# A change to a kernel

A Trainium2 kernel in raw Bass. Each change is traced through the code before it is run; then its result is given, and at the end why.

## The inputs

From the reference program:

~~~python
kernel_name = 'mk_cond_resid_d2_seqx_r2_c85c95'
~~~

The reference program's inputs, by name, type and shape:

~~~text
x: float32 [8, 512, 512]
cond_1024: float32 [8, 512]
L0_cond_base_layer: float32 [512, 512]
L0_cond_w1: float32 [512, 512]
L0_cond_b1: float32 [512]
L0_cond_w2: float32 [512, 8192]
L0_cond_b2: float32 [8192]
L0_cond_ln_g: float32 [512]
L0_cond_ln_b: float32 [512]
L1_cond_router_W: float32 [1024, 8]
L1_cond_router_bias: float32 [8]
L1_cond_w1: float32 [512, 1024]
L1_cond_w3: float32 [512, 1024]
L1_cond_w2: float32 [1024, 512]
L1_cond_W1e: float32 [8, 512, 512]
L1_cond_W2e: float32 [8, 512, 512]
~~~

## The kernel

This version passes the check below. Parts that the changes do not touch are left out, as marked.

~~~python
from contextlib import ExitStack
import concourse.bass as bass
from concourse import mybir
ALU = mybir.AluOpType
ACT = mybir.ActivationFunctionType
F32 = mybir.dt.float32
F32R = mybir.dt.float32r
I32 = mybir.dt.int32
U32 = mybir.dt.uint32
AX = mybir.AxisListType.X
ds = bass.ds
P = 128
TOPK = 2
# ... lines 14 to 20 stand in the diff
    NB, T, D = x.shape
    KC = D // P
    TT = T // P
    HS = w1.shape[1]
    HC = HS // P
    E, _, HE = w1e.shape
    RK = cw2.shape[1] // (2 * D)
    N = NB * T
    NT = N // P
    REGION = N + P
    ROWS = E * REGION + P
    STACK = GROUPS[-1] + RK
# ... lines 33 to 39 stand in the diff
    assert NB == 8 and T == D == HE == CH and TT == KC == 4 and E == 8 and HS == 1024 and RK == 8
    xw_d = nc.dram_tensor("xw_d", (NB, 2, RK, D), F32, kind="Internal").ap()
    x1_d = nc.dram_tensor("x1_d", (N, D), F32, kind="Internal").ap()
    x1T_d = nc.dram_tensor("x1T_d", (P, NB, KC * T), F32, kind="Internal").ap()
    xs_d = nc.dram_tensor("xs_d", (ROWS, D), F32, kind="Internal").ap()
    tab_d = nc.dram_tensor("tab_d", (TAB, 8), I32, kind="Internal").ap()
    ys_d = nc.dram_tensor("ys_d", (PAIRS_MAX * 2 * P, D), F32, kind="Internal").ap()
    x_view = x.rearrange("b (t p) d -> p (b t) d", p=P)
    out_view = out.rearrange("b (t p) d -> p (b t) d", p=P)
    x1_view = x1_d.rearrange("(n p) d -> p n d", p=P)
    w1e_view = w1e.rearrange("e (k p) n -> p (e k) n", p=P)
    w2e_view = w2e.rearrange("e (k p) n -> p (e k) n", p=P)
    cw2_view = cw2.rearrange("(k p) n -> p k n", p=P)
    def row_bc(v, parts):
        return v.rearrange("(a n) -> a n", a=1).broadcast_to([parts, v.shape[0]])
    with ExitStack() as ctx:
        def sb(name, shape, dt=F32, where=ctx):
            return where.enter_context(nc.sbuf_tensor(name, shape, dt))
        def sem(name):
            return ctx.enter_context(nc.semaphore(name))
# ... lines 60 to 65 left out
        TX, TH, HP, YP = K[0], K[1], L, Rb
        w13h = sb("w13h", [P, 2, KC, HS], F32R)
        w13l = sb("w13l", [P, 2, KC, HS], F32R)
        w2h = sb("w2h", [P, HC, D], F32R)
        w2l = sb("w2l", [P, HC, D], F32R)
        ident = sb("ident", [P, P])
        upper = sb("upper", [P, P])
        ones = sb("ones", [P, P])
        zeros = sb("zeros", [P, P])
        iota8 = sb("iota8", [P, E])
        iotap = sb("iotap", [P, 1])
        tb = sb("tb", [P, NB, E])
        rbias = sb("rbias", [P, E])
        rwhl = sb("rwhl", [P, KC, 2 * E], F32R)
        pos_all = sb("pos_all", [P, NT * TOPK])
        ypos = sb("ypos", [P, NT * TOPK], I32)
        gate_all = sb("gate_all", [P, NT * TOPK])
        pos_fix = sb("pos_fix", [P, 2, TT * TOPK], I32)
# ... lines 84 to 90 stand in the diff
        x1h = sb("x1h", [P, KC, T], F32R, over1)
        x1l = sb("x1l", [P, KC, T], F32R, over1)
        over1.close()
        with ExitStack() as over1:
            xgh = sb("xgh", [P, KC, P], F32R, over1)
            xgl = sb("xgl", [P, KC, P], F32R, over1)
            hTh = sb("hTh", [P, KC, P], F32R, over1)
            hTl = sb("hTl", [P, KC, P], F32R, over1)
            hg = sb("hg", [P, HE], F32, over1)
            yo = sb("yo", [P, 2, D], F32, over1)
        over1 = ctx.enter_context(ExitStack())
        sb("over1_hold", [P, 2 * KC * T], F32, over1)
# ... lines 103 to 113 stand in the diff
                lnb = sb("lnb", [8, D], F32, z)
                cb1b = sb("cb1b", [8, D], F32, z)
                ae = sb("ae", [8, D], F32, z)
                hc_ = sb("hcond", [8, D], F32, z)
                actT = sb("actT", [P, 3, KC, 8], F32, z)
                stats = sb("stats", [8, 16], F32, z)
                rwr = sb("rwr", [P, 2 * KC, E], F32, z)
                tbs = sb("tbs", [8, NB, E], F32, z)
            xTh = sb("xTh", [P, KC, T], F32R, st)
            xTl = sb("xTl", [P, KC, T], F32R, st)
            layf = sb("layf", [P, 2, D], F32, st)
            layh = sb("layh", [P, KC, D], F32R, st)
            layl = sb("layl", [P, KC, D], F32R, st)
            stkr = sb("stkr", [STACK, 2, D], F32, st)
            stk = sb("stk", [STACK, 2, D], F32R, st)
            x1T = sb("x1T", [P, KC, T], F32, st)
            x1tok = sb("x1tok", [P, 2, TT, D], F32, st)
            rs = [sb(f"rs{i}", [P, TT, TOPK, E], F32, st) for i in range(4)]
            zT = sb("zT", [2 * E, T], F32, st)
            mx = sb("mx", [P, TT, E], F32, st)
            mk = sb("mk", [P, TT + 1, E], F32, st)
            mi = sb("mi", [P, TT, E], U32, st)
            sg = sb("sg", [P, TT * TOPK], F32, st)
            msk = sb("msk", [P, TT, TOPK, E], F32, st)
        slf = sb("slf", [P, 2, T])
        gTh = sb("gTh", [P, 2, T], F32R)
        gTl = sb("gTl", [P, 2, T], F32R)
        tw = sb("tw", [P, 12, E])
# ... lines 142 to 147 stand in the diff
            weh = sb("weh", [P, 2, 2 * WSL], F32R, st)
            wel = sb("wel", [P, 2, 2 * WSL], F32R, st)
        with ExitStack() as st:
            x1raw = sb("x1raw", [P, KC * T], F32, st)
            xres = sb("xres", [P, TT, D], F32, st)
# ... lines 153 to 159 stand in the diff
                  (("sp", nc.sync), ("pool", nc.gpsimd), ("dve", nc.vector), ("act", nc.scalar), ("pe", nc.tensor))}
        d0 = sem("d0")
        p0 = sem("p0")
        a0 = sem("a0")
        xw_ps = sem("xw_ps")
        xw_sb = sem("xw_sb")
        xwc_out = [sem(f"xwc_out{i}") for i in range(2)]
        wsh = sem("wsh")
        wsl = sem("wsl")
        x_in = [sem(f"x_in{c}") for c in range(KC)]
        stk_in = sem("stk_in")
        stk_hi = sem("stk_hi")
        stk_lo = sem("stk_lo")
        xt_ps = sem("xt_ps")
        xt_hi = sem("xt_hi")
        xt_lo = sem("xt_lo")
        lay_ps = sem("lay_ps")
        lay_f = sem("lay_f")
# ... lines 178 to 229 left out
        we_hi = sem("we_hi")
        we_lo = sem("we_lo")
        x1raw0_in = sem("x1raw0_in")
        x1raw_in = sem("x1raw_in")
        assert WSL == KC * T
        xres_in = sem("xres_in")
        xf_hi = sem("xf_hi")
        xf_lo = sem("xf_lo")
        pos_f = sem("pos_f")
        y_in = sem("y_in")
        gate_f = sem("gate_f")
        acc = sem("acc")
        comb = sem("comb")
        out_st = sem("out_st")
        block = ctx.enter_context(nc.Block())
        N_SMALL = 9
        AFTER = {2: (2, 3), 6: (4,), 9: (5,)}
        X_AFTER = {11: (0,), 12: (1,), 13: (2,), 14: (3,)}
# ... lines 248 to 253 stand in the diff
            alone(eng)
            return eng.value_load(tab_i[0:1, ds(at * 8 + col, 1)], min_val=lo, max_val=hi)
        def blocks(eng, body, done):
            for b in range(3):
                body(b, b % 2)
            with eng.Fori(1, (NB - 2) // 2) as i:
                body(i * 2 + 1, 1)
                body(i * 2 + 2, 0)
            body(NB - 1, 1)
            done()
        def tiles(eng, pairs, body):
            body(0)
            with eng.Fori(1, pairs) as j:
                body(j)
        def alone(eng):
            eng.sem_inc(waited[eng.engine], 1)
        def first(b):
            return isinstance(b, int) and b == 0
# ... lines 272 to 280 stand in the diff
            if h >= 2:
                eng.wait_ge(ffn.o_ps, b * (HC - 1) + (h - 1))
            elif not none:
                eng.wait_ge(*((ffn.o_ps, b * (HC - 1)) if h == 0 else (ffn.sum_ps, b * TT)))
        def ffn_act(act, ffn, b, none):
            for h in range(HC):
                n = b * HC + h
                act.wait_ge(ffn.u_ps, n + 1)
                if h >= 2 or not none:
                    act.wait_ge(ffn.g_lo, n - 1)
                nc.scalar.activation(slf[:, h % 2], U[h % 2][:], ACT.Silu).then_inc(ffn.silu, 1)
                act.wait_ge(ffn.g_f, n + 1)
                before(act, ffn, b, h, none)
                nc.scalar.copy(gTh[:, h % 2], slf[:, h % 2]).then_inc(ffn.g_hi, 1)
        def ffn_dve(dve, ffn, b, after={}):
            for h in range(HC):
                n = b * HC + h
                dve.wait_ge(ffn.silu, n + 1)
                dve.wait_ge(ffn.v_ps, n + 1)
                nc.vector.tensor_tensor(slf[:, h % 2], V[h % 2][:], slf[:, h % 2], ALU.mult).then_inc(ffn.g_f, 1)
                dve.wait_ge(ffn.g_hi, n + 1)
                nc.vector.tensor_tensor(gTl[:, h % 2], slf[:, h % 2], gTh[:, h % 2].bitcast(F32),
                                        ALU.subtract).then_inc(ffn.g_lo, 1)
                if h in after:
                    after[h]()
# ... lines 306 to 319 stand in the diff
                             ).then_inc(stk_in, 16)
        @block.sync
        def _(sp):
            for dst, src in ((craw[:], cond), (lng[:], row_bc(ln_g, 8)), (lnb[:], row_bc(ln_b, 8)),
                             (w1c[:], cw1.rearrange("(k p) n -> p k n", p=P)),
                             (cb1b[:], row_bc(cb1, 8)),
# ... lines 326 to 352 stand in the diff
            load_stack(sp, 0)
            def store_tok(b, slot):
                sp.wait_ge(tok_sb, b * TT + TT)
                sp.dma_start(x1_view[:, ds(b * TT, TT), :], x1tok[:, slot]).then_inc(x1_out[slot], 16)
            def body(b, slot):
                if not last(b):
# ... lines 359 to 364 stand in the diff
                    if not last(b):
# ... lines 366 to 371 stand in the diff
            def done():
                store_tok(NB - 1, 1)
                zero_src = zeros[:].unsqueeze(1).broadcast_to([P, KC, P])
                def zero_rows(row):
                    return xs_d[ds(row, P), :].rearrange("r (k c) -> r k c", k=KC)
                sp.wait_ge(consts, 8)
                sp.dma_start(zero_rows(E * REGION), zero_src).then_inc(pad_out, 16)
                for t in range(N * TOPK // P, 2 * PAIRS_MAX):
                    sp.dma_start(ys_d[t * P:(t + 1) * P, :].rearrange("r (k c) -> r k c", k=KC), zero_src).then_inc(pad_out, 16)
                sp.wait_ge(tabs, 1)
                sp.dma_start(tab_d, tabi[0:TAB]).then_inc(tab_out, 16)
                sp.wait_ge(tab_out, 16)
                sp.dma_start(tab_i[:], tab_d.rearrange("(a p) c -> a (p c)", a=1)).then_inc(tab_in, 16)
                sp.wait_ge(tab_in, 16)
                with sp.Fori(0, E) as e:
                    row = value(sp, PAD, e, E * REGION - P)
                    sp.dma_start(zero_rows(row), zero_src).then_inc(pad_out, 16)
                sp.wait_ge(pad_out, 16 * (E + 1 + 2 * PAIRS_MAX - N * TOPK // P))
# ... lines 390 to 440 left out
                fblock(b, False)
            fblock(NB - 2, True)
            sp.wait_ge(out_st, 16 * (NB - 1 + TT))
        @block.gpsimd
        def _(pool):
            nc.gpsimd.memset(ident[:], 0.0).then_inc(consts, 1)
            nc.gpsimd.memset(ones[:], 1.0).then_inc(consts, 1)
            pool.wait_ge(consts, 2)
            nc.gpsimd.affine_select(out=ident[:], in_=ident[:], compare_op=ALU.not_equal, fill=1.0, base=0,
                                    pattern=[[-1, P]], channel_multiplier=1).then_inc(consts, 1)
            nc.gpsimd.affine_select(out=upper[:], in_=ones[:], compare_op=ALU.is_gt, fill=0.0, base=0,
                                    pattern=[[1, P]], channel_multiplier=-1).then_inc(consts, 1)
            nc.gpsimd.iota(iota8[:], pattern=[[1, E]], base=0, channel_multiplier=0,
                           allow_small_or_imprecise_dtypes=True).then_inc(consts, 1)
            nc.gpsimd.iota(iotap[:], pattern=[[1, 1]], base=0, channel_multiplier=1,
                           allow_small_or_imprecise_dtypes=True).then_inc(consts, 1)
            nc.gpsimd.memset(zeros[:], 0.0).then_inc(consts, 1)
# ... lines 458 to 465 stand in the diff
                pool.wait_ge(tok_sb, b * TT + TT)
                alone(pool)
                for t in range(TT):
                    for k in range(TOPK):
                        c = t * TOPK + k
                        pool.indirect_dma_start(
                            out=xs_d, out_offset=bass.IndirectOffsetOnAxis(ap=pos_fix[:, slot, c:c + 1].bitcast(U32), axis=0),
                            in_=x1tok[:, slot, t, :], in_offset=None).then_inc(scat[slot], 16)
            def body(b, slot):
                for c in range(0, KC, 2 if last(b) else 1):
                    pool.wait_ge(x1_hi, b * KC + c + 1)
                    nc.gpsimd.tensor_tensor(x1l[:, c], x1T[:, c], x1h[:, c].bitcast(F32),
                                            ALU.subtract).then_inc(x1_lo, 1)
                if not first(b):
                    scatter(b - 1, 1 - slot)
            def done():
                scatter(NB - 1, (NB - 1) % 2)
# ... lines 483 to 489 left out
            def cut_expert(k):
# ... lines 491 to 494 left out
                for m, view in ((0, w1e_view), (1, w2e_view)):
                    raw = weraw[:].rearrange("p (k n) -> p k n", k=KC)
                    if not (first(k) and m == 0):
# ... lines 498 to 515 left out
                pool.wait_ge(y_out[s], pairs * 16)
            pool.wait_ge(y_ps, pairs * 2 + 1)
            alone(pool)
            def gather(b, m):
                nc.gpsimd.tensor_copy(pos_fix[:, 0], ypos[:, ds(b * (TT * TOPK), TT * TOPK)]).then_inc(pos_f, 1)
                pool.wait_ge(pos_f, m + 1)
                if not (isinstance(m, int) and m == 0):
                    pool.wait_ge(comb, m * TT)
                alone(pool)
                for c in range(TT * TOPK):
                    pool.indirect_dma_start(
                        out=yb[:, c, :], out_offset=None, in_=ys_d,
                        in_offset=bass.IndirectOffsetOnAxis(ap=pos_fix[:, 0, c:c + 1].bitcast(U32), axis=0)
                    ).then_inc(y_in, 16)
                pool.wait_ge(y_in, (m + 1) * (16 * TT * TOPK))
            gather(NB - 1, 0)
            with pool.Fori(0, NB - 1) as b:
                gather(b, b + 1)
# ... lines 534 to 551 stand in the diff
                    act.wait_ge(lay_ps, b * KC)
                nc.scalar.copy(stk[:], stkr[:]).then_inc(stk_hi, 1)
            def cut_xt(b, c):
                act.wait_ge(xt_ps, b * KC + c + 1)
                nc.scalar.copy(xTh[:, c], K[c % 2][:]).then_inc(xt_hi, 1)
            def cut_layer(b, c):
                act.wait_ge(lay_f, b * KC + c + 1)
                nc.scalar.copy(layh[:, c], layf[:, c % 2]).then_inc(lay_hi, 1)
            def exp_scores(b):
                act.wait_ge(z_sb, b + 1)
                nc.scalar.activation(rs[1][:, :, 0], rs[0][:, :, 0], ACT.Exp, scale=-1.0).then_inc(ez, 1)
            def keep_tok(b, slot, t):
                act.wait_ge(tok_ps, b * TT + t + 1)
                nc.scalar.copy(x1tok[:, slot, t], K[TOK_BANK[t]][:]).then_inc(tok_sb, 1)
            def keep_scores(b):
# ... lines 567 to 574 stand in the diff
                cut_xt(0, c)
                cut_layer(0, c)
# ... lines 577 to 589 stand in the diff
                    exp_scores(b - 1)
                    act.wait_ge(x1T_out, b * 16)
                    act.wait_ge(x1_lo, b * KC)
                if not last(b):
                    cut_xt(b + 1, 0)
                for c in range(KC):
                    act.wait_ge(main_ps, b * KC + c + 1)
                    nc.scalar.copy(x1T[:, c], M[c][:]).then_inc(x1_f, 1)
                if not last(b):
                    cut_xt(b + 1, 1)
                    cut_layer(b + 1, 0)
                    cut_layer(b + 1, 1)
                wait_slot(b, slot)
                for c in range(KC):
                    if c >= 2:
                        keep_tok(b, slot, c - 2)
# ... lines 606 to 611 stand in the diff
                    return
                act.wait_ge(scat[slot], half * (16 * TT * TOPK))
                act.wait_ge(x1_out[slot], half * 16)
            def done():
                keep_tok(NB - 1, 1, 2)
                keep_tok(NB - 1, 1, 3)
                keep_scores(NB - 1)
                exp_scores(NB - 1)
            blocks(act, body, done)
            ffn_act(act, S, 0, True)
            def cut_x(n):
                act.wait_ge(xg_ps, n)
                nc.scalar.copy(xgh[:].rearrange("p k n -> p (k n)"), TX[:]).then_inc(xg_hi, 1)
            def gelu(n):
                act.wait_ge(h_ps, n)
                nc.scalar.activation(hg[:], HP[:], ACT.Gelu).then_inc(h_g, 1)
            def cut_h(n):
                act.wait_ge(ht_ps, n)
                nc.scalar.copy(hTh[:].rearrange("p k n -> p (k n)"), TH[:]).then_inc(ht_hi, 1)
            act.wait_ge(S.g_lo, HC)
# ... lines 632 to 647 left out
            def fblock(b):
                if first(b):
                    act.wait_ge(x1raw0_in, 16)
                else:
                    act.wait_ge(x1raw_in, b * 16)
                    act.wait_ge(F.v_ps, b * HC)
                for c in range(KC):
                    nc.scalar.copy(x1h[:, c], x1raw[:, c * T:(c + 1) * T]).then_inc(xf_hi, 1)
                ffn_act(act, F, b, first(b))
# ... lines 657 to 659 left out
        def tables(dve):
# ... lines 661 to 665 left out
            tt, ts, red = nc.vector.tensor_tensor, nc.vector.tensor_scalar, nc.vector.tensor_reduce
# ... lines 667 to 680 left out
            link(tt(rows, rows, past, ALU.mult))
# ... lines 682 to 685 left out
            link(tt(t7, active, past, ALU.mult))
# ... lines 687 to 689 left out
            link(tt(tmp[1], tmp[1], tmp[2], ALU.min))
# ... lines 691 to 699 left out
            link(tt(t8, t8, nt, ALU.mult))
            link(red(col[FREE], t8, AX, ALU.add))
            link(tt(t9, ident[:, 0:E], run[:, 1, TT], ALU.mult))
# ... lines 703 to 708 left out
        def rows_in_ys(dve):
# ... lines 710 to 714 left out
            tt, ts = nc.vector.tensor_tensor, nc.vector.tensor_scalar
# ... lines 716 to 718 left out
            for e in range(1, E):
                link(ts(step[:], pos_all[:], float(e * REGION), t9[:, e - 1:e], ALU.is_ge, ALU.mult))
                link(tt(slots[:], slots[:], step[:], ALU.add))
            nc.vector.tensor_copy(ypos[:], slots[:]).then_inc(tabs, 1)
        def gate_weights(dve):
# ... lines 724 to 728 left out
            tt, ts = nc.vector.tensor_tensor, nc.vector.tensor_scalar
            gall = gate_all[:].rearrange("p (t k) -> p t k", k=TOPK)
            den, r = step[:, 0:NT], step[:, NT:2 * NT]
            c, h = slots[:, 0:NT], slots[:, NT:2 * NT]
            dve.wait_ge(tabs, 3)
            link(tt(den, gall[:, :, 0], gall[:, :, 1], ALU.add))
            link(ts(r, den, GATE_EPS, None, ALU.add))
            link(ts(c, den, GATE_EPS, None, ALU.is_gt))
            link(nc.vector.reciprocal(r, r))
            link(ts(h, c, -0.5 / 3, 0.5 / 3, ALU.mult, ALU.add))
            link(nc.vector.scalar_tensor_tensor(out=r, in0=r, scalar=1.0 / 3, in1=c, op0=ALU.mult, op1=ALU.mult))
            link(tt(gall, gall, r.unsqueeze(2).broadcast_to([P, NT, TOPK]), ALU.mult))
            link(tt(gall, gall, h.unsqueeze(2).broadcast_to([P, NT, TOPK]), ALU.add))
        @block.vector
        def _(dve):
            tt, ts = nc.vector.tensor_tensor, nc.vector.tensor_scalar
            n0 = [0]
            def link(ins):
                n0[0] += 1
                ins.then_inc(d0, 1)
# ... lines 749 to 755 stand in the diff
            link(nc.vector.bn_aggr(stats[:, 6:8], stats[:, 0:6]))
            link(ts(stats[:, 8:9], stats[:, 7:8], LN_EPS, None, ALU.add))
            assert n0[0] == D_VAR
            dve.wait_ge(a0, 1)
            link(nc.vector.reciprocal(stats[:, 10:11], stats[:, 9:10]))
            link(ts(ae[:], craw[:], stats[:, 6:7], stats[:, 10:11], ALU.subtract, ALU.mult))
            link(tt(ae[:], ae[:], lng[:], ALU.mult))
            link(tt(ae[:], ae[:], lnb[:], ALU.add))
            assert n0[0] == D_AE
            dve.wait_ge(p0, 1)
# ... lines 766 to 773 stand in the diff
            dve.wait_ge(p0, 4)
            link(nc.vector.tensor_copy(actT[:, 2].rearrange("p k b -> p (k b)"), K[0][:, 0:KC * 8]))
            assert n0[0] == D_HT
            dve.wait_ge(a0, 3)
            link(tt(rwhl[:, :, E:2 * E], rwr[:, 0:KC, :], rwhl[:, :, 0:E].bitcast(F32), ALU.subtract))
            dve.wait_ge(p0, 5)
            link(nc.vector.tensor_copy(stats[:, 8:16], Rb[0:8, 0:E]))
            dve.wait_ge(consts, 7)
            link(tt(tbs[:], ident[0:8, 0:NB].unsqueeze(2).broadcast_to([8, NB, E]),
                    stats[:, 8:16].unsqueeze(1).broadcast_to([8, NB, E]), ALU.mult))
            assert n0[0] == D_TBS
# ... lines 785 to 791 stand in the diff
                    dve.wait_ge(xwc_out[n % 2], 16 * (n // 2))
                for q in range(QUADS):
                    ws = slice(q * WPC // QUADS, (q + 1) * WPC // QUADS)
                    ins = tt(xwc[:, n % 2, :, ws].rearrange("b r w -> b w r"),
# ... lines 796 to 803 stand in the diff
                last_ins = nc.vector.scalar_tensor_tensor(out=v, in0=ident[:], scalar=2.0, in1=v,
                                                          op0=ALU.mult, op1=ALU.add).then_inc(dr, 1)
            ts(run[:, 1, TT], iota8[:], float(REGION), None, ALU.mult).then_inc(dr, 1)
            tt(sum16[:], ident[0:2 * E, 0:E], ident[0:2 * E, E:2 * E], ALU.add).then_inc(dr, 1)
# ... lines 808 to 814 stand in the diff
            def add_base(b, c):
                dve.wait_ge(lay_ps, b * KC + c + 1)
                tt(layf[:, c % 2], L[:], basep[:, c], ALU.add).then_inc(lay_f, 1)
            def cut_layer(b, c):
                dve.wait_ge(lay_hi, b * KC + c + 1)
                tt(layl[:, c], layf[:, c % 2], layh[:, c].bitcast(F32), ALU.subtract).then_inc(lay_lo, 1)
            CHOICE, WEIGHTS, PLACES = 5 + 2 * TT, 2, 2
            CHAIN = CHOICE + WEIGHTS + PLACES
            z, e_, s = (rs[i][:, :, 0] for i in range(3))
            def chain(b, start):
                k = [start]
                def step(ins):
                    k[0] += 1
                    ins.then_inc(dr, 1)
                def link(ins):
                    step(ins)
                    dve.wait_ge(dr, b * CHAIN + (DR0 + k[0]))
                return k, step, link
            def add_condition(b):
                dve.wait_ge(z_ps, b + 1)
                tt(z, Rb[:, 0:TT * E].rearrange("p (t e) -> p t e", t=TT),
                   tb[:, ds(b, 1), :].broadcast_to([P, TT, E]), ALU.add).then_inc(z_sb, 1)
            def choose(b):
# ... lines 838 to 841 left out
                link(tt(z, s, rbias[:].unsqueeze(1).broadcast_to([P, TT, E]), ALU.add))
# ... lines 843 to 849 left out
                link(tt(msk[:], iota8[:].unsqueeze(1).unsqueeze(1).broadcast_to([P, TT, TOPK, E]),
                        mx[:, :, 0:TOPK].unsqueeze(3).broadcast_to([P, TT, TOPK, E]), ALU.is_equal))
                tt(mk[:, 0:TT], msk[:, :, 0], msk[:, :, 1], ALU.add).then_inc(masks, 1)
                assert k[0] == CHOICE, k[0]
            def weigh(b):
                k, step, link = chain(b, CHOICE)
                link(tt(rs[3][:], msk[:], s.unsqueeze(2).broadcast_to([P, TT, TOPK, E]), ALU.mult))
# ... lines 857 to 859 left out
                assert k[0] == CHOICE + WEIGHTS, k[0]
            def places(b, slot):
                k, step, link = chain(b, CHOICE + WEIGHTS)
                dve.wait_ge(rank_ps, b + 1)
                link(tt(run[:, slot], Rb[:, RANKS].rearrange("p (t e) -> p t e", e=E),
                        run[:, 1 - slot, TT].unsqueeze(1).broadcast_to([P, TT + 1, E]), ALU.add))
                link(tt(rs[3][:], msk[:], run[:, slot, 0:TT].unsqueeze(2).broadcast_to([P, TT, TOPK, E]), ALU.mult))
                pf = sg[:].rearrange("p (t k) -> p t k", k=TOPK)
                nc.vector.tensor_reduce(pf, rs[3][:], AX, ALU.add).then_inc(masks, 1)
                assert k[0] == CHAIN, k[0]
            def store_places(b, slot):
                dve.wait_ge(masks, b * 2 + 2)
                nc.vector.tensor_copy(pos_all[:, ds(b * (TT * TOPK), TT * TOPK)], sg[:]).then_inc(places_all, 1)
                half = (b - slot) >> 1
                if not isinstance(b, int) or half > 0:
                    dve.wait_ge(scat[slot], half * (16 * TT * TOPK))
                nc.vector.tensor_copy(pos_fix[:, slot], sg[:]).then_inc(pos_rdy, 1)
            def cut_stack(b):
                dve.wait_ge(stk_hi, b + 1)
                for a, g in ((0, GROUPS[1]), (1, GROUPS[2])):
                    s = stk[g:g + RK, a]
                    tt(s, stkr[g:g + RK, a], s.bitcast(F32), ALU.subtract).then_inc(stk_lo, 1)
            cut_stack(0)
            for c in range(2):
                cut_xt(0, c)
                add_base(0, c)
# ... lines 886 to 896 stand in the diff
                    choose(b - 1)
                if not last(b):
                    cut_xt(b + 1, 0)
                    add_base(b + 1, 0)
                    cut_xt(b + 1, 1)
                    cut_layer(b + 1, 0)
                    add_base(b + 1, 1)
                    cut_layer(b + 1, 1)
                if not first(b):
# ... lines 906 to 916 stand in the diff
                places(NB - 1, 1)
                store_places(NB - 1, 1)
                dve.wait_ge(places_all, NB)
            blocks(dve, body, done)
            ffn_dve(dve, S, 0, {1: lambda: tables(dve), 3: lambda: rows_in_ys(dve), 5: lambda: gate_weights(dve)})
            def cut_x(n):
                dve.wait_ge(xg_hi, n)
                tt(xgl[:].rearrange("p k n -> p (k n)"), TX[:],
                   xgh[:].rearrange("p k n -> p (k n)").bitcast(F32), ALU.subtract).then_inc(xg_lo, 1)
            def cut_h(n):
                dve.wait_ge(ht_hi, n)
                tt(hTl[:].rearrange("p k n -> p (k n)"), TH[:],
                   hTh[:].rearrange("p k n -> p (k n)").bitcast(F32), ALU.subtract).then_inc(ht_lo, 1)
            dve.wait_ge(tab_in, 16)
            cut_x(1)
            cut_x(2)
            cut_h(1)
            pairs = value(dve, PAIRS, 0, PAIRS_MAX, 1)
            def rpair(j):
                for s in range(2):
# ... lines 937 to 939 left out
                    if not first(j):
# ... lines 941 to 948 left out
            def add_shared(t, of, n, done_):
                if isinstance(of, int) and of == 0:
# ... lines 951 to 979 left out
            def cut_block(b):
                for c in range(KC):
                    dve.wait_ge(xf_hi, b * KC + c + 1)
                    if first(b) and c in (1, 2):
                        dve.wait_ge(y_out[c - 1], pairs * 16)
                    tt(x1l[:, c], x1raw[:, c * T:(c + 1) * T], x1h[:, c].bitcast(F32),
# ... lines 986 to 992 left out
            ffn_dve(dve, F, NB - 2, {2: lambda: end_sum(NB - 2), HC - 2: lambda: last_sum(NB - 2, NB - 1)})
# ... lines 994 to 996 left out
        def _(pe):
# ... lines 998 to 1002 left out
            def turn8(dst, src, k):
                return nc.tensor.transpose(dst[:, k * 8:(k + 1) * 8], src[:, k * P:(k + 1) * P], ident[0:8, 0:8])
# ... lines 1005 to 1027 left out
            for n in range(NCH):
                pe.wait_ge(w2c_in[n % RING], 32 * (n // RING + 1))
                if n >= 2:
                    pe.wait_ge(xw_sb, n - 1)
                for k in range(KC):
                    for q in range(QUADS):
                        last_mm = mm(M[n % 2][32 * q:32 * q + 8, 0:P], actT[:, 2, k], w2c[:, n % RING, k, q * P:(q + 1) * P],
                                     start=(k == 0), stop=(k == KC - 1), tile_position=(0, 32 * q))
                last_mm.then_inc(xw_ps, 1)
            def xtr(b, c):
                pe.wait_ge(x_in[c], b * 16 + 16)
                if c == 0 and not first(b):
                    if isinstance(b, int) and b == 1:
# ... lines 1041 to 1043 left out
                elif c == 1 and not first(b):
                    pe.wait_ge(xt_lo, b * KC)
                elif c >= 2 and first(b):
# ... lines 1047 to 1054 left out
            def lay(b, c):
                pe.wait_ge(stk_lo, b * 2 + 2)
                if c > 0 or not first(b):
                    pe.wait_ge(lay_f, b * KC + c)
                mm(L[:], stk[:, 0, c * P:(c + 1) * P], stk[:, 1], start=True, stop=True).then_inc(lay_ps, 1)
            def main(b, c):
                pe.wait_ge(xt_lo, b * KC + c + 1)
                pe.wait_ge(lay_lo, b * KC + c + 1)
                for o in range(KC):
                    if c == 0 and not first(b):
                        pe.wait_ge(x1_f, b * KC + (o - 3))
                    cols = slice(o * P, (o + 1) * P)
# ... lines 1067 to 1069 left out
            def tok(b, t):
                pe.wait_ge(x1_f, b * KC + KC)
                if t == 0:
                    pe.wait_ge(*((tok_sb, b * TT) if last(b) else (xt_lo, b * KC + 5)))
                elif t == 1:
                    pe.wait_ge(xt_lo, b * KC + (4 if last(b) else 6))
                elif t == 2:
                    pe.wait_ge(tok_sb, b * TT + 2)
                else:
                    pe.wait_ge(*((tok_sb, b * TT + 1) if last(b) else (xt_lo, b * KC + 7)))
                for o in range(KC):
                    last_mm = nc.tensor.transpose(K[TOK_BANK[t]][:, o * P:(o + 1) * P], x1T[:, o, t * P:(t + 1) * P], ident[:])
                last_mm.then_inc(tok_ps, 1)
            def router(b):
                pe.wait_ge(x1_lo, b * KC + KC)
                if not first(b):
# ... lines 1086 to 1095 left out
            def rank(b):
                pe.wait_ge(masks, b * 2 + 1)
                out = Rb[:, RANKS].rearrange("p (t e) -> p t e", e=E)
# ... lines 1099 to 1106 left out
            def body(b, slot):
# ... lines 1108 to 1110 left out
                if not first(b):
                    tok(b - 1, 2)
                main(b, 1)
                if not first(b):
# ... lines 1115 to 1117 left out
                if not first(b):
                    router(b - 1)
                if not last(b):
                    xtr(b + 1, 0)
                if not first(b):
                    turn(b - 1)
                main(b, 2)
                if not last(b):
                    lay(b + 1, 0)
                main(b, 3)
                if not last(b):
                    xtr(b + 1, 1)
                tok(b, 0)
                if not last(b):
                    lay(b + 1, 1)
                tok(b, 1)
                if not first(b):
# ... lines 1135 to 1141 left out
            def ffn(S, b, banks, x_ready, between, sum_free):
                def sums(h):
                    pe.wait_ge(S.g_lo, b * HC + h + 1)
                    for t in range(TT):
                        if h == 0:
                            sum_free(t)
                        rows = slice(t * P, (t + 1) * P)
                        s_ = h % 2
                        last_mm = mm3(M[t][:], gTh[:, s_, rows], gTl[:, s_, rows], w2h[:, h], w2l[:, h], h == 0, h == HC - 1)
                        if h == HC - 1:
                            last_mm.then_inc(S.sum_ps, 1)
                    if h < HC - 1:
                        last_mm.then_inc(S.o_ps, 1)
                for h in range(HC):
                    n = b * HC + h
                    if h < 2 and banks is not None:
                        banks(h)
                    else:
                        pe.wait_ge(S.silu, n - 1)
                        pe.wait_ge(S.g_f, n - 1)
                    cols = slice(h * P, (h + 1) * P)
                    for i, (bank, s_) in enumerate(((U[h % 2], S.u_ps), (V[h % 2], S.v_ps))):
                        for k in range(KC):
                            if h == 0 and i == 0:
                                x_ready(k)
                            last_mm = mm3(bank[:], w13h[:, i, k, cols], w13l[:, i, k, cols], x1h[:, k], x1l[:, k],
                                          k == 0, k == KC - 1)
                        last_mm.then_inc(s_, 1)
                    if h == 0:
                        between()
# ... lines 1172 to 1177 stand in the diff
                if h == 1:
                    pe.wait_ge(pos_rdy, NB)
            def between_s():
                rank(NB - 1)
                pe.wait_ge(rank_ps, NB)
                pe.sem_inc(y_ps, 1)
            ffn(S, 0, banks_s, lambda k: pe.wait_ge(x1_lo, NB * KC), between_s,
                lambda t: pe.wait_ge(x1_hi, NB * KC))
            pe.wait_ge(tab_in, 16)
            pe.wait_ge(S.silu, HC)
            pe.wait_ge(S.g_f, HC)
            def tx(t, slot):
                pe.wait_ge(xr_in[slot], ((t - slot) >> 1) * 16 + 16)
                pe.wait_ge(xg_lo, t)
                for k in range(KC):
                    last_mm = nc.tensor.transpose(TX[:, k * P:(k + 1) * P], xr[:, slot, k * P:(k + 1) * P], ident[:])
                last_mm.then_inc(xg_ps, 1)
            def expert(t, m, o, ah, al, ready, free, done_):
# ... lines 1196 to 1231 left out
            def fblock(b):
                ffn(F, b, (lambda h: None) if first(b) else None, lambda k: pe.wait_ge(xf_lo, b * KC + k + 1),
# ... lines 1234 to 1241 left out
def kernel(**inputs):
# ... lines 1243 to 1248 left out
    for name in _INS:
        a = _np.ascontiguousarray(inputs[name])
        arrays[f"in_{name}_dram"] = a
        args.append(nc.dram_tensor(f"in_{name}_dram", a.shape, _mybir.dt.from_np(a.dtype), kind="ExternalInput").ap())
    for i, (shape, dtype) in enumerate(_OUTS):
        dt = _mybir.dt.from_np(_np.dtype(dtype))
        args.append(nc.dram_tensor(f"out_{i}_dram", shape, dt, kind="ExternalOutput").ap())
# ... lines 1256 to 1259 left out
~~~

## The check

Each version is built for the chip and then run in the instruction-level simulator with its race detector on. The run must end, and the outputs must be finite and agree with the reference within bounds. A version can fail by a data race, a semaphore race, a deadlock, NaN or inf, wrong values, a read of memory that it has not written, or a refusal by the build. The simulator fills memory that was never written with NaN and refuses most reads of bytes that still belong to an earlier tile.

## Change 1, to the kernel above

~~~diff
--- before.py
+++ after.py
@@ -14,7 +14,7 @@
 LN_EPS = 1e-5
 GATE_EPS = 1e-9
 CH = 512
-RING = 3
+RING = 4
 GROUPS = (0, 32, 64)
 ROW, WOFF, WCNT, AROW, FREE, PAD, PAIRS, NACT = range(8)
 def build(nc, x, cond, base, cw1, cb1, cw2, cb2, ln_g, ln_b, rw, rb, w1, w3, w2, w1e, w2e, out):
@@ -33,7 +33,8 @@
     NCH = cw2.shape[1] // CH
     WPC = CH // RK
     WSL = KC * HE
-    HALF = KC // 2
+    PIECE = HS
+    PIECES = (2 * KC * HS + HC * D) // PIECE
     TILES = (N * TOPK + E * (P - 1)) // P
     PAIRS_MAX = (TILES + 1) // 2
     TAB = -(-(TILES + 5) // 8) * 8
@@ -84,7 +85,6 @@
         gate_fix = sb("gate_fix", [P, TT * TOPK])
         tabi = sb("tabi", [P, 8], I32)
         tab = sb("tab", [P, 8])
-        tab_i = sb("tab_i", [1, TAB * 8], I32)
         run = sb("run", [P, 2, TT + 1, E])
         sum16 = sb("sum16", [2 * E, E])
         over1 = ExitStack()
@@ -103,11 +103,11 @@
         with ExitStack() as st:
             basep = sb("basep", [P, KC, D], F32, st)
             xtok = sb("xtok", [P, TT, D], F32, st)
+            wraw = sb("wraw", [P, PIECE], F32, st)
             with ExitStack() as z:
                 w2c = sb("w2c", [P, RING, KC, CH], F32, z)
                 b2c = sb("b2c", [8, RING, CH], F32, z)
                 w1c = sb("w1c", [P, KC, D], F32, z)
-                wraw = sb("wraw", [P, 2, 2048], F32, z)
                 xwc = sb("xwc", [8, 2, RK, WPC], F32, z)
                 craw = sb("craw", [8, D], F32, z)
                 lng = sb("lng", [8, D], F32, z)
@@ -142,6 +142,7 @@
         twi = sb("twi", [P, 4, E], I32)
         step = sb("step", [P, NT * TOPK])
         slots = sb("slots", [P, NT * TOPK])
+        tab_i = sb("tab_i", [1, TAB * 8], I32)
         with ExitStack() as st:
             weraw = sb("weraw", [P, WSL], F32, st)
             xr = sb("xr", [P, 2, D], F32, st)
@@ -153,7 +154,7 @@
             yb = sb("yb", [P, TT * TOPK, D], F32, st)
         small_in = sem("small_in")
         w2c_in = [sem(f"w2c_in{i}") for i in range(RING)]
-        wraw_in = [sem(f"wraw_in{i}") for i in range(2)]
+        wraw_in = sem("wraw_in")
         base_in = sem("base_in")
         consts = sem("consts")
         waited = {e.engine: sem(f"waited_{n}") for n, e in
@@ -248,6 +249,13 @@
         QUADS = 4
         TOK_BANK = (0, 1, 1, 0)
         RANKS = slice(64, 64 + (TT + 1) * E)
+        PIECE_AT = {(-1, 0): 0, (-1, 1): 1, (-1, 2): 2, (0, 1): 3, (0, 2): 4, (0, 3): 5, (1, 2): 6, (1, 3): 7,
+                    (2, 2): 8, (2, 3): 9, (NB - 1, 1): 10, (NB - 1, 2): 11}
+        assert len(PIECE_AT) == PIECES
+        X_AFTER = {12: (0,), 13: (1,), 14: (2,), 15: (3,)}
+        QUADS = 4
+        TOK_BANK = (0, 1, 1, 0)
+        RANKS = slice(64, 64 + (TT + 1) * E)
         PIECES = 6
         D_VAR, D_RSTD, D_AE, D_CT, D_AET, D_HPRE, D_HT, D_TBS, D_TB = 3, 4, 7, 8, 9, 10, 11, 14, 15
         def value(eng, col, at, hi, lo=0):
@@ -272,9 +280,13 @@
         def last(b):
             return isinstance(b, int) and b == NB - 1
         def piece_of(w13, w2x, i):
-            if i < 4:
-                return w13[:, i // 2, (i % 2) * HALF:(i % 2 + 1) * HALF].rearrange("p k n -> p (k n)")
-            return w2x[:, (i - 4) * KC:(i - 3) * KC].rearrange("p k n -> p (k n)")
+            if i < 2 * KC:
+                return w13[:, i // KC, i % KC]
+            k = PIECE // D
+            return w2x[:, (i - 2 * KC) * k:(i - 2 * KC + 1) * k].rearrange("p k n -> p (k n)")
+        def piece_at(b, point, do):
+            if isinstance(b, int) and (b, point) in PIECE_AT:
+                do(PIECE_AT[b, point])
         def flat(a):
             return a.rearrange("p k n -> p (k n)")
         def before(eng, ffn, b, h, none):
@@ -306,14 +318,17 @@
         def store_factors(sp, n):
             ab, w0 = n // (NCH // 2), n % (NCH // 2) * WPC
             sp.dma_start(xw_d[:, ab, :, w0:w0 + WPC], xwc[:, n % 2]).then_inc(xwc_out[n % 2], 16)
-        def load_piece(sp, shared, i):
-            w, half = shared[i]
-            if i >= 2:
-                sp.wait_ge(wsh, i - 1)
-                sp.wait_ge(wsl, i - 1)
-            k = w.shape[0] // P // 2
-            src = w.rearrange("(k p) n -> p k n", p=P)[:, half * k:(half + 1) * k, :]
-            sp.dma_start(wraw[:, i % 2].rearrange("p (k n) -> p k n", k=k), src).then_inc(wraw_in[i % 2], 16)
+        def load_piece(sp, i):
+            if i > 0:
+                sp.wait_ge(wsh, i)
+                sp.wait_ge(wsl, i)
+            if i < 2 * KC:
+                src = (w1, w3)[i // KC][i % KC * P:(i % KC + 1) * P, :]
+                sp.dma_start(wraw[:], src).then_inc(wraw_in, 16)
+            else:
+                k = PIECE // D
+                src = w2.rearrange("(k p) n -> p k n", p=P)[:, (i - 2 * KC) * k:(i - 2 * KC + 1) * k, :]
+                sp.dma_start(wraw[:].rearrange("p (k n) -> p k n", k=k), src).then_inc(wraw_in, 16)
         def load_stack(sp, b):
             for g in GROUPS:
                 sp.dma_start(stkr[g:g + RK], xw_d[ds(b, 1)].rearrange("b a r d -> (b r) a d")
@@ -326,27 +341,24 @@
                              (rwr[:], rw.rearrange("(k p) e -> p k e", p=P)),
                              (rbias[:], row_bc(rb, P))):
                 sp.dma_start(dst, src).then_inc(small_in, 16)
-            shared = [(w1, 0), (w1, 1), (w3, 0), (w3, 1), (w2, 0), (w2, 1)]
-            load_piece(sp, shared, 0)
-            load_piece(sp, shared, 1)
             for n in range(NCH):
                 r = n % RING
                 if n >= RING:
                     sp.wait_ge(xw_sb, n - RING + 1)
+                    store_factors(sp, n - RING)
                 sp.dma_start(w2c[:, r], cw2_view[:, :, n * CH:(n + 1) * CH]).then_inc(w2c_in[r], 16)
                 sp.dma_start(b2c[:, r], row_bc(cb2[n * CH:(n + 1) * CH], 8)).then_inc(w2c_in[r], 16)
-                for i in AFTER.get(n, ()):
-                    load_piece(sp, shared, i)
+                if n == RING - 1:
+                    load_piece(sp, 0)
                 for c in X_AFTER.get(n, ()):
                     sp.dma_start(xtok[:, :, c * P:(c + 1) * P],
                                  x_view[:, 0:TT, c * P:(c + 1) * P]).then_inc(x_in[c], 16)
-                if n >= 2:
-                    sp.wait_ge(xw_sb, n - 1)
-                    store_factors(sp, n - 2)
+            load_piece(sp, 1)
             sp.dma_start(basep[:], base.rearrange("(k p) n -> p k n", p=P)).then_inc(base_in, 16)
-            for n in (NCH - 2, NCH - 1):
+            for n in range(NCH - RING, NCH):
                 sp.wait_ge(xw_sb, n + 1)
                 store_factors(sp, n)
+            load_piece(sp, 2)
             for i in range(2):
                 sp.wait_ge(xwc_out[i], 16 * NCH // 2)
             sp.wait_ge(consts, 8)
@@ -359,6 +371,7 @@
                     sp.wait_ge(stk_hi, b + 1)
                     sp.wait_ge(stk_lo, b * 2 + 2)
                     load_stack(sp, b + 1)
+                piece_at(b, 1, lambda i: load_piece(sp, i))
                 for c in range(KC):
                     if c == 3 and not first(b):
                         store_tok(b - 1, 1 - slot)
@@ -366,6 +379,8 @@
                         sp.wait_ge(xt_ps, b * KC + c + 1)
                         sp.dma_start(xtok[:, :, c * P:(c + 1) * P],
                                      x_view[:, ds((b + 1) * TT, TT), c * P:(c + 1) * P]).then_inc(x_in[c], 16)
+                piece_at(b, 2, lambda i: load_piece(sp, i))
+                piece_at(b, 3, lambda i: load_piece(sp, i))
                 sp.wait_ge(x1_f, b * KC + KC)
                 sp.dma_start(x1T_d[:, ds(b, 1), :].rearrange("p b n -> p (b n)"),
                              x1T[:].rearrange("p k n -> p (k n)")).then_inc(x1T_out, 16)
@@ -458,8 +473,6 @@
             pool.wait_ge(xw_ps, NCH)
             pool.wait_ge(xw_sb, NCH)
             pool.wait_ge(p0, 5)
-            pool.wait_ge(wsh, PIECES)
-            pool.wait_ge(wsl, PIECES)
             nc.gpsimd.memset(stkr[:], 0.0).then_inc(consts, 1)
             def scatter(b, slot):
                 pool.wait_ge(pos_rdy, b + 1)
@@ -534,18 +547,16 @@
         @block.scalar
         def _(act):
             def cut_piece(i):
-                act.wait_ge(wraw_in[i % 2], 16 * (i // 2 + 1))
-                nc.scalar.copy(piece_of(w13h, w2h, i), wraw[:, i % 2]).then_inc(wsh, 1)
+                act.wait_ge(wraw_in, 16 * (i + 1))
+                nc.scalar.copy(piece_of(w13h, w2h, i), wraw[:]).then_inc(wsh, 1)
             act.wait_ge(d0, D_VAR)
             nc.scalar.activation(stats[:, 9:10], stats[:, 8:9], ACT.Sqrt).then_inc(a0, 1)
-            for i in range(2):
-                cut_piece(i)
             act.wait_ge(d0, D_HPRE)
             nc.scalar.activation(hc_[:], ae[:], ACT.Gelu).then_inc(a0, 1)
             act.wait_ge(small_in, 16 * 7)
             nc.scalar.copy(rwhl[:, :, 0:E], rwr[:, 0:KC, :]).then_inc(a0, 1)
-            for i in range(2, PIECES):
-                cut_piece(i)
+            for i in range(3):
+                piece_at(-1, i, cut_piece)
             def cut_stack(b):
                 act.wait_ge(stk_in, b * 48 + 48)
                 if not first(b):
@@ -567,8 +578,6 @@
                 act.wait_ge(zt_ps, b + 1)
                 nc.scalar.copy(zT[:], Rb[0:2 * E, :]).then_inc(zt_sb, 1)
             act.wait_ge(xw_ps, NCH)
-            act.wait_ge(wsh, PIECES)
-            act.wait_ge(wsl, PIECES)
             cut_stack(0)
             act.wait_ge(xw_sb, NCH)
             for c in range(2):
@@ -577,13 +586,15 @@
             def body(b, slot):
                 cut_xt(b, 2)
                 cut_layer(b, 2)
+                piece_at(b, 1, cut_piece)
                 if not first(b):
                     keep_tok(b - 1, 1 - slot, 2)
                     keep_tok(b - 1, 1 - slot, 3)
                 cut_xt(b, 3)
+                if not first(b):
+                    keep_scores(b - 1)
                 cut_layer(b, 3)
-                if not first(b):
-                    keep_scores(b - 1)
+                piece_at(b, 2, cut_piece)
                 if not last(b):
                     cut_stack(b + 1)
                 if not first(b):
@@ -606,6 +617,7 @@
                     if c == 0:
                         act.wait_ge(x1_f, b * KC + KC)
                     nc.scalar.copy(x1h[:, c], x1T[:, c]).then_inc(x1_hi, 1)
+                piece_at(b, 3, cut_piece)
             def wait_slot(b, slot):
                 half = (b - slot) >> 1
                 if isinstance(b, int) and half == 0:
@@ -749,7 +761,7 @@
                 dve.wait_ge(d0, n0[0])
             def cut_piece(i):
                 dve.wait_ge(wsh, i + 1)
-                tt(piece_of(w13l, w2l, i), wraw[:, i % 2], piece_of(w13h, w2h, i).bitcast(F32),
+                tt(piece_of(w13l, w2l, i), wraw[:], piece_of(w13h, w2h, i).bitcast(F32),
                    ALU.subtract).then_inc(wsl, 1)
             dve.wait_ge(small_in, 16 * 7)
             link(nc.vector.bn_stats(stats[:, 0:6], craw[:]))
@@ -766,8 +778,6 @@
             link(nc.vector.tensor_copy(actT[:, 0].rearrange("p k b -> p (k b)"), K[0][:, 0:KC * 8]))
             dve.wait_ge(p0, 2)
             link(nc.vector.tensor_copy(actT[:, 1].rearrange("p k b -> p (k b)"), K[1][:, 0:KC * 8]))
-            for i in range(2):
-                cut_piece(i)
             dve.wait_ge(p0, 3)
             link(tt(ae[:], L[0:8, :], cb1b[:], ALU.add))
             assert n0[0] == D_HPRE
@@ -785,7 +795,7 @@
             dve.wait_ge(p0, 6)
             link(nc.vector.tensor_copy(tb[:].rearrange("p b e -> p (b e)"), Rb[:, 64:64 + NB * E]))
             assert n0[0] == D_TB
-            cut_piece(2)
+            piece_at(-1, 0, cut_piece)
             for n in range(NCH):
                 dve.wait_ge(xw_ps, n + 1)
                 if n >= 2:
@@ -796,8 +806,7 @@
                              M[n % 2][32 * q:32 * q + 8, 0:P].rearrange("b (w r) -> b w r", r=RK),
                              b2c[:, n % RING, q * P:(q + 1) * P].rearrange("b (w r) -> b w r", r=RK), ALU.add)
                 ins.then_inc(xw_sb, 1)
-                if n in (0, 6, 9):
-                    cut_piece((0, 6, 9).index(n) + 3)
+            piece_at(-1, 1, cut_piece)
             dve.wait_ge(base_in, 16)
             for c in range(KC):
                 v = basep[:, c, c * P:(c + 1) * P]
@@ -808,7 +817,7 @@
             ts(mk[:, TT], iota8[:], 0.0, None, ALU.mult).then_inc(dr, 1)
             DR0 = 7
             dve.wait_ge(dr, DR0)
-            dve.wait_ge(wsl, PIECES)
+            piece_at(-1, 2, cut_piece)
             def cut_xt(b, c):
                 dve.wait_ge(xt_hi, b * KC + c + 1)
                 tt(xTl[:, c], K[c % 2][:], xTh[:, c].bitcast(F32), ALU.subtract).then_inc(xt_lo, 1)
@@ -886,11 +895,14 @@
                 cut_layer(0, c)
             def body(b, slot):
                 for c in (2, 3):
+                    if c == 3:
+                        piece_at(b, 1, cut_piece)
                     cut_xt(b, c)
                     add_base(b, c)
                     cut_layer(b, c)
                 if not first(b):
                     add_condition(b - 1)
+                piece_at(b, 2, cut_piece)
                 if not last(b):
                     cut_stack(b + 1)
                 if not first(b):
@@ -906,11 +918,14 @@
                     weigh(b - 1)
                     places(b - 1, 1 - slot)
                     store_places(b - 1, 1 - slot)
-                if last(b):
+                if not last(b):
+                    piece_at(b, 3, cut_piece)
+                else:
                     for c in range(1, KC, 2):
                         dve.wait_ge(x1_hi, b * KC + c + 1)
                         tt(x1l[:, c], x1T[:, c], x1h[:, c].bitcast(F32), ALU.subtract).then_inc(x1_lo, 1)
             def done():
+                piece_at(NB - 1, 3, cut_piece)
                 add_condition(NB - 1)
                 choose(NB - 1)
                 weigh(NB - 1)
@@ -1172,6 +1187,7 @@
                     else:
                         sums(h - 1)
                 sums(HC - 1)
+            pe.wait_ge(wsl, PIECES)
             def banks_s(h):
                 pe.wait_ge(tok_sb, NB * TT)
                 pe.wait_ge(lay_f, NB * KC)
~~~

### Trace

1. Hunks in order.
- RING 3→4: w2c, b2c, w2c_in.
- HALF is replaced by PIECE = 1024 and PIECES = (8192+4096)/1024 = 12.
- tab_i moves behind slots. wraw becomes one [P,1024] buffer outside z, and wraw_in one semaphore.
- PIECE_AT, a new X_AFTER and repeated QUADS, TOK_BANK and RANKS are added; the context line `PIECES = 6` stays below them.
- piece_of, piece_at and load_piece are rewritten; SP's first loop and body are rescheduled.
- Pool loses its wsh/wsl waits.
- ACT: cut_piece placement, two waits gone, keep_scores ahead of cut_layer(b,3).
- DVE: cut_piece placement, `dve.wait_ge(wsl, PIECES)` gone.
- PE gains `pe.wait_ge(wsl, PIECES)`.

2. Shapes. Pieces 0..7 are `w13[:, i // KC, i % KC]`, [P,1024], from 128 rows of w1 or w3. Pieces 8..11 take k = 2 chunks of w2x, 2*512 = 1024. Both match wraw. All twelve cover both weights. The assert sees 12 entries and PIECES 12, since the reassignment comes after it. NCH = 8192/512 = 16, so X_AFTER key 15 is reached.

3. Space in bytes per partition.
- Persistent: weights 98304, four squares 2048, small tensors 1860 without tab_i, over1 16384; sum 118596. Lines 60 to 65 are not printed.
- First phase: basep 8192, xtok 8192, wraw 4096, then the larger of z and its overlay.
- z is 32768+8192+8192+4096+12288+960 = 66496. The overlay is 73408.
- Total 118596+93888 = 212484.
- Expert phase: 118596+13312+2560+8192+4096+65536 = 212292, the same total as before the change.
- The Trainium skill's SBUF page gives about 208 KiB usable, about 212,800. The margin is about 300 bytes, so it fits on the printed lines, and only 192 above what was already accepted.

4. Overlay aliasing, offsets from z's start. stkr lies at 36864–40960. Does Pool's memset, now without wsh/wsl, hit something live? That range is b2c slots 2 and 3 (b2c 32768–40960). Its last reader is the DVE add of chunk 15, and `pool.wait_ge(xw_sb, NCH)` covers it. xwc, still being read by store DMAs, is at 49152–53248, clear of stkr. x1T (45056–53248) does cover xwc, but ACT writes x1T only after stk_in, issued after SP waited xwc_out 128 twice. stk at 40960 covers w1c; consts 8 carries p0 5. layf, layh, layl and xT lie on w2c and b2c, released by xw_ps and xw_sb at NCH. wraw is no longer under any of these.

5. Late aliases. tab_i is at 13312–15872, over xtok. SP writes it after `sp.wait_ge(tabs, 1)`, which DVE raises inside the shared ffn, after PE finished every xtr. weraw at 15872–24064 now covers wraw (16384–20480). Pool loads it only after `tab_in`, which SP raises in done() only after tabs, and DVE's cut_piece(11), which itself waited ACT's wsh 12, precedes that on DVE.

6. SP's first loop. n=3 issues piece 0 with no wait. n=4 waits xw_sb 1 and stores chunk 0; n=15 waits xw_sb 12 and stores 11. Can DVE starve on xwc_out? Chunk n needs store n-2: chunk 13 needs store 11, issued at n=15. Chunks 14 and 15 need stores 12 and 13, issued after load_piece(1). That load waits wsh 1 and wsl 1, both reached by cut_piece(0) ahead of DVE's loop. No cycle. load_piece(2) waits wsl 2, from cut_piece(1) after DVE's loop, by which time stores 12..15 are issued. Each w2c slot reload is gated by `sp.wait_ge(xw_sb, n - RING + 1)`.

7. wraw reuse. Load i waits wsh ≥ i and wsl ≥ i, so both readers of piece i-1 are done. Loads are therefore serial, and wraw_in 16*(i+1) can be met by load i only. DVE waits wsh i+1, which carries the DMA.

8. Pipeline, b=0. SP loads 3 after wsl 3. ACT cuts 3 after cut_layer(0,2); DVE cuts 3 before cut_xt(0,3). SP then waits xt_ps 4 and issues load 4, and 5 after wsl 5. ACT's cut 4 follows cut_layer(0,3), whose inputs need nothing from SP after load 3. DVE's cut 4 precedes cut_stack(1), whose stkr load was issued earlier in SP's body. ACT and DVE cut 5 at the end of the body.

9. b=1 and 2. Load 6 follows the x loads for block 2 and store_tok(0), which needs tok_sb 4 from keep_tok before ACT's cut 6. DVE's cut 6 follows add_condition(0); that needs turn(0), behind xtr(2,0), whose x_in load SP already issued. Load 8 waits wsl 8, from the end of DVE's body 1 after places(0); that needs PE's rank, with no SP work from body 2. Fori trips have a non-int b and cut nothing. b=7: load 10 waits wsl 10 (piece 9 in block 2), and 11 follows store_tok(6).

10. keep_scores(b-1) now precedes cut_layer(b,3). Does PE's router(b-1) need lay_hi or lay_lo b*4+4? It follows main(b,1), which needs lay_lo b*4+2; main(b,2) comes later. tok(b-1,3) wants xt_lo b*4+3, which DVE gives at c=2. PE lines 1086 to 1095, 1108 to 1110 and 1115 to 1117 are left out; nothing printed closes a cycle.

11. `PIECES = 6` is what the nested PE function reads, so PE waits for wsl 6, not 12. Can PE read uncut weights? Before its first weight matmul `x_ready(0)` waits x1_lo ≥ 32. The last block's c = 1 and 3 increments come from DVE, in body(7) after cut_piece(10) and cut_piece(11). The total is exactly 32, so DVE's last one is required. VectorE's queue is strict FIFO by the Trainium skill's PSUM page, and dr waits in choose(6) sit between. The kernel already leans on a later DVE completion covering earlier ones: xw_sb is raised only on the fourth quad. ACT's hi halves are carried by wsh. The short count thus does no harm.

12. Weighing: the wrong-looking constant is covered by x1_lo, the narrow space total fits, and no wait cycle appears. The riskiest new access is PE's read of w2l pieces 10 and 11 under a wait for 6; `lambda k: pe.wait_ge(x1_lo, NB * KC)` closes it. The forecast is a pass, with residual doubt about unprinted PE waits and the narrow margin.

Verdict before the run: it passes the check (chance of passing: 83 in 100).

### Result

The version passed the check.

## Why change 1 passed

A near version deadlocked:

~~~text
DeadlockException: Deadlock detected!
simulate(): machine quiescent with 52 timeline(s) still parked — deadlock:
  core 0 I-1204: parked on SemWait { wait: SyncWait { sync_type: semaphore, id: 105, ant_name: Some("wraw_in"), wait_mode: sem_ge_imm, wait_value: Some(16), wait_reg: None }, receive_overhead_ns: 8 }
  core 0 I-1884: parked on SemWait { wait: SyncWait { sync_type: semaphore, id: 120, ant_name: Some("wsh"), wait_mode: sem_ge_imm, wait_value: Some(1), wait_reg: None }, receive_overhead_ns: 7 }
[cut]
~~~

From that version to this one:

~~~diff
--- before.py
+++ after.py
@@ -346,4 +346,5 @@
                 if n >= RING:
                     sp.wait_ge(xw_sb, n - RING + 1)
+                    store_factors(sp, n - RING)
                 sp.dma_start(w2c[:, r], cw2_view[:, :, n * CH:(n + 1) * CH]).then_inc(w2c_in[r], 16)
                 sp.dma_start(b2c[:, r], row_bc(cb2[n * CH:(n + 1) * CH], 8)).then_inc(w2c_in[r], 16)
@@ -353,10 +354,7 @@
                     sp.dma_start(xtok[:, :, c * P:(c + 1) * P],
                                  x_view[:, 0:TT, c * P:(c + 1) * P]).then_inc(x_in[c], 16)
-                if n >= 2:
-                    sp.wait_ge(xw_sb, n - 1)
-                    store_factors(sp, n - 2)
             load_piece(sp, 1)
             sp.dma_start(basep[:], base.rearrange("(k p) n -> p k n", p=P)).then_inc(base_in, 16)
-            for n in (NCH - 2, NCH - 1):
+            for n in range(NCH - RING, NCH):
                 sp.wait_ge(xw_sb, n + 1)
                 store_factors(sp, n)
~~~

The easiest break is SP's start-up. DVE runs `piece_at(-1, 0, cut_piece)` before its chunk loop, so nothing raises `xw_sb` until piece 0 is cut. That cut waits `wsh` 1, which ACT raises only after `wraw_in` 16, and SP issues piece 0 at `if n == RING - 1:`, that is n = 3. SP must therefore not wait on `xw_sb` before n = 3.

In this version its first such wait is under `if n >= RING:`, at n = 4 for the value 1, after the load. From there the stores follow `store_factors(sp, n - RING)`, and `range(NCH - RING, NCH)` stores 12 to 15.

The near version kept `if n >= 2:` with `sp.wait_ge(xw_sb, n - 1)`. At n = 2 SP waits for `xw_sb` 1 and never reaches n = 3. The message fits: I-1204, parked on `wraw_in` at 16, is likely ACT's `cut_piece(0)`; I-1884, on `wsh` at 1, likely DVE's. SP's own park is not in the lines printed.

The rule comes from the code: each queue stops at its first unmet wait, and those three waits form a ring. The kernel before the change had the same store lines, but it issued its first two pieces ahead of the loop, and the third, which DVE also cut before its chunk loop, at n = 2 through `AFTER`, ahead of that iteration's `xw_sb` wait.

The trace in hindsight. The forecast was right. Step 6 decided it: "n=3 issues piece 0 with no wait. n=4 waits xw_sb 1" is the order that the near version broke, though the step asks only about `xwc_out` and does not spell out the ring through `cut_piece(0)`. The byte totals 212484 and 212292 recount, as do the 32 increments of `x1_lo`. Step 10 rests partly on left-out PE lines. The result settles the unseen waits and the narrow margin for the build and the simulator; a run on a chip is not run.

To carry over. When a load is moved inside a loop of another queue's waits, list every wait that queue meets before the load and check that none depends on a consumer which itself needs that load.
